# A change to a kernel

A Trainium2 kernel in raw Bass. Each change is traced through the code before it is run; then its result is given, and at the end why.

## The inputs

From the reference program:

~~~python
kernel_name = 'mk_adaln_attn_ffn_d1_seqx_r4_448bc6'
~~~

The reference program's inputs, by name, type and shape:

~~~text
x: float32 [32, 64, 1024]
itok_B_3_7: int32 [32]
itok_B_6_15: int32 [32]
L0_cond_weight: float32 [8, 1024, 1024]
L0_attn_w_qkv: float32 [3072, 1024]
L0_attn_q_ln_w: float32 [1024]
L0_attn_q_ln_b: float32 [1024]
L0_attn_k_ln_w: float32 [1024]
L0_attn_k_ln_b: float32 [1024]
L0_attn_w_out: float32 [1024, 1024]
L0_cond2_base_weight: float32 [1024, 1024]
L0_cond2_base_bias: float32 [1024]
L0_cond2_lora_A_w: float32 [32, 16, 1024]
L0_cond2_lora_B_w: float32 [32, 1024, 16]
L0_ffn_W: float32 [1024, 1024]
L0_ffn_b: float32 [1024]
L0_ffn_A: float32 [64, 1024]
L0_ffn_B: float32 [1024, 64]
L0_ffn_gate_w: float32 [4, 1024]
L0_ffn_gate_b: float32 [4]
~~~

## The kernel

This version passes the check below. Parts that the changes do not touch are left out, as marked.

~~~python
from contextlib import ExitStack
import numpy as np
import concourse.bass as bass
from concourse import mybir
ALU = mybir.AluOpType
ACT = mybir.ActivationFunctionType
AX_X = mybir.AxisListType.X
F32 = mybir.dt.float32
F32R = mybir.dt.float32r
I32 = mybir.dt.int32
P = 128
MASKED = -3.0e38
CLIP = 8.0
LN_EPS = 1e-5
QUARTERS = 4
RAW_SLOTS = 8
Q, K, V, O, H, F = range(6)
def adaln_attention_ffn(nc, x, ids_expert, ids_lora, w_cond, w_qkv, q_w, q_b, k_w, k_b, w_out,
                        w_base, b_base, lora_a, lora_b, w_ffn, b_ffn, ffn_a, ffn_b, gate_w, gate_b, out):
    B, S, D = x.shape
    E = w_cond.shape[0]
    KC = D // P
    NT = B * S // P
    PAIRS = NT // 2
    HEADS = 32
    DH = D // HEADS
    QO = D // QUARTERS
    OB = QO // P
    RANK = lora_a.shape[1]
    N_LORA = lora_a.shape[0]
    MAXR = ffn_a.shape[0]
    NG = gate_w.shape[0]
    AG = MAXR + NG
    R2 = 2 * RANK
    FCH = (D + AG) // 3
    assert S * 2 == P and FCH * 3 == D + AG and 4 * R2 == P and 2 * MAXR == P and NG == 4
    assert RAW_SLOTS == KC and E * OB == 2 * RAW_SLOTS and OB == 2 and E == 8
    assert D % 512 == 0 and NT % 2 == 0 and HEADS * S == 2048
    SCALE = float(DH) ** -0.5
    SLOPES = [float(np.float32(1.0) / np.float32(2.0) ** np.float32((h + 1) * 8.0 / HEADS)) for h in range(HEADS)]
    x_rows = x.rearrange("b s d -> (b s) d").rearrange("(t p) d -> t p d", p=P)
    out_rows = out.rearrange("b s d -> (b s) d").rearrange("(t p) d -> t p d", p=P)
    wc_rows = w_cond.rearrange("e (q ob p) i -> q ob e p i", q=QUARTERS, p=P)
    w_rows = {Q: w_qkv[0:D, :], K: w_qkv[D:2 * D, :], V: w_qkv[2 * D:3 * D, :], O: w_out, H: w_base, F: w_ffn}
    lora_b_rows = lora_b.rearrange("n (o p) r -> n p o r", p=P)
    ffn_b_rows = ffn_b.rearrange("(o p) r -> p o r", p=P)
    def dram(name, chunked):
        return nc.dram_tensor(name, (NT, P, KC, P) if chunked else (NT, P, D), F32).ap()
    xT_d = dram("xT_d", True)
    cT_d = dram("cT_d", True)
    tr_d = {Q: dram("qT_d", True), K: dram("kT_d", True), V: dram("attT_d", True),
            O: dram("x1T_d", True), H: dram("hT_d", True)}
    x1_d = dram("x1_d", False)
    act_src = {Q: cT_d, K: cT_d, V: cT_d, O: tr_d[V], H: tr_d[O], F: tr_d[H]}
    with ExitStack() as ctx:
        def sb(name, shape, dt=F32, scope=ctx):
            return scope.enter_context(nc.sbuf_tensor(name, shape, dt))
        def sem(name):
            return ctx.enter_context(nc.semaphore(name))
        def sem2(name):
            return [sem(f"{name}{u}") for u in range(2)]
        ident = sb("ident", [P, P])
        ids_sb = sb("ids_sb", [1, 2 * B], I32)
        ln_cols = sb("ln_cols", [P, 4, KC])
        eps_col = sb("eps_col", [P, 1])
        bn_st = sb("bn_st", [P, 2, 6])
        mean_var = sb("mean_var", [P, 2])
        std_rstd = sb("std_rstd", [P, 2])
        wait_pad = sb("wait_pad", [P, 1])
        seq_mask = sb("seq_mask", [R2, P])
# ... lines 71 to 82 stand in the diff
        w_lo = [sb("w0_lo", [P, KC, D], F32R), sb("w1_lo", [P, KC, AG + D], F32R)]
        act_raw = sb("act_raw", [P, 2, KC, P])
        act_hi = sb("act_hi", [P, 2, KC, P], F32R)
        act_lo = sb("act_lo", [P, 2, KC, P], F32R)
        nat = sb("nat", [P, 2, D])
        aux = sb("aux", [P, 2, D])
        tr_sb = sb("tr_sb", [P, 2, KC, P])
        attn = ExitStack()
        v_bd = sb("v_bd", [P, 2, HEADS // 2, 2 * DH], F32, attn)
        alibi = sb("alibi", [P, HEADS, S], F32, attn)
        pT_sb = sb("pT_sb", [P, 2, 4, P], F32, attn)
        rel = sb("rel", [P, S], F32, attn)
        smax = sb("smax", [P, HEADS], F32, attn)
        ssum = sb("ssum", [P, HEADS], F32, attn)
        attn.close()
        bias_row = sb("bias_row", [P, D])
        la_T = sb("la_T", [P, KC, R2])
        lb_raw = sb("lb_raw", [P, KC, R2])
        lb_parts = sb("lb_parts", [P, KC, 4, R2])
        lb_st = sb("lb_st", [P, D], F32R)
        u_seq = sb("u_seq", [R2, P])
        u_st = sb("u_st", [P, P], F32R)
        a_msk = sb("a_msk", [P, MAXR])
# ... lines 106 to 109 left out
        scores = nat[:, :, :].rearrange("p a n -> p (a n)").rearrange("p (h k) -> p h k", k=S)
# ... lines 111 to 121 left out
        wc_loaded = [sem(f"wc_loaded{s}") for s in range(RAW_SLOTS)]
        wc_turned, wc_hi_ready, wc_lo_ready = (
            [sem(f"{n}{b}") for b in range(4)] for n in ("wc_turned", "wc_hi_ready", "wc_lo_ready"))
        xT_loaded, xs_hi_ready, xs_lo_ready, c_low_ready, c_summed, c_ready, cpair_done, c_turned, cT_ready, cT_stored = (
            sem2(n) for n in ("xT_loaded", "xs_hi_ready", "xs_lo_ready", "c_low_ready", "c_summed", "c_ready",
                              "cpair_done", "c_turned", "cT_ready", "cT_stored"))
        cfirst_done, w_loaded = sem("cfirst_done"), sem("w_loaded")
        w_turned, w_hi_ready, w_lo_ready = (sem2(n) for n in ("w_turned", "w_hi_ready", "w_lo_ready"))
# ... lines 130 to 138 left out
        alibi_step = sem("alibi_step")
# ... lines 140 to 163 left out
        def turns(q, m, s):
            return RAW_SLOTS * q + RAW_SLOTS // 2 * m + s // 2
        def over_phases(eng, before, main, prep, tail, mid):
            for p in (Q, K, V, O, H, F):
# ... lines 168 to 170 left out
                if p != Q:
# ... lines 172 to 199 left out
        def _(sp):
# ... lines 201 to 205 left out
            def load_block(q, m, s):
                if q == QUARTERS:
                    sp.dma_start(wc_raw[:, s, :], w_rows[Q][s * P:(s + 1) * P, :]).then_inc(wc_loaded[s], 16)
                else:
                    sp.dma_start(wc_raw[:, s, :], wc_rows[q, s % OB, (RAW_SLOTS * m + s) // OB, :, :]).then_inc(wc_loaded[s], 16)
            def load_next(q, slots):
                for s in slots:
                    sp.wait_ge(wc_turned[banks(s)[1]], turns(q, 1, s) + 1)
                    load_block(q + 1, 0, s)
            def load_x(t, u):
                sp.dma_start(x_in[:, u, :, :].rearrange("p k n -> p (k n)"),
                             x_rows[bass.ds(t, 1), :, :].rearrange("a p d -> p (a d)")).then_inc(x_loaded[u], 16)
            def load_xT(q, t, i, u):
                sp.wait_ge(xs_lo_ready[u], PAIRS * q + i)
                sp.wait_ge(xT_stored[u], 16 * PAIRS)
                sp.dma_start(x_tr[:, u, :, :].rearrange("p k n -> p (k n)"),
                             xT_d[bass.ds(t, 1), :, :, :].rearrange("a p k n -> p (a k n)")).then_inc(xT_loaded[u], 16)
            def quarter(q):
                def main(t, j, u):
                    last = isinstance(t, int) and t >= NT - 2
                    if q == 0:
                        if not last:
                            sp.wait_ge(x_turned, t + 1)
                            load_x(t + 2, u)
                        sp.wait_ge(x_copied_a, t + 1)
                        sp.wait_ge(x_copied_v, t + 1)
                        sp.dma_start(xT_d[bass.ds(t, 1), :, :, :].rearrange("a p k n -> p (a k n)"),
                                     x_tr[:, u, :, :].rearrange("p k n -> p (k n)")).then_inc(xT_stored[u], 16)
                    elif not last:
# ... lines 235 to 240 stand in the diff
                    sp.wait_ge(cT_ready[u], PAIRS * q + j + 1)
                    sp.dma_start(cT_d[bass.ds(t, 1), :, OB * q:OB * q + OB, :].rearrange("a p k n -> p (a k n)"),
                                 cT_sb[:, u, :, :].rearrange("p k n -> p (k n)")).then_inc(cT_stored[u], 16)
                for s in range(RAW_SLOTS):
                    sp.wait_ge(wc_turned[banks(s)[1]], turns(q, 0, s) + 1)
# ... lines 246 to 260 stand in the diff
                    sp.dma_start(w_raw[0:MAXR, :], ffn_a).then_inc(w_loaded, 16)
                    sp.dma_start(w_raw[MAXR:AG, :], gate_w).then_inc(w_loaded, 16)
                elif p == O:
                    for g in range(4):
                        src = w_out.rearrange("n (c g d) -> n g c d", g=4, d=DH)[bass.ds(b * P, P), g, :, :]
                        sp.dma_start(w_raw[:, g * KC * DH:(g + 1) * KC * DH].rearrange("p (c d) -> p c d", d=DH), src).then_inc(w_loaded, 16)
                else:
                    sp.dma_start(w_raw[:, :], w_rows[p][bass.ds(b * P, P), :]).then_inc(w_loaded, 16)
            def load_act(p, t, i, u):
                sp.wait_ge(act_lo_ready[u], uses(p, i))
                if p == H and not (isinstance(t, int) and t < 2):
# ... lines 272 to 277 stand in the diff
                    sp.wait_ge(tr_stored[u], 16 * (uses(O, i) + 1))
                if p == F:
                    sp.wait_ge(tr_stored[u], 16 * (uses(H, i) + 1))
                sp.dma_start(act_raw[:, u, :, :].rearrange("p k n -> p (k n)"),
                             act_src[p][bass.ds(t, 1), :, :, :].rearrange("a p k n -> p (a k n)")).then_inc(act_loaded[u], 16)
            def load_lora(t):
                adapters = [sp.value_load(ids_sb[0:1, bass.ds(B + 2 * t + s, 1)], min_val=0, max_val=N_LORA - 1) for s in range(2)]
                sp.wait_ge(lb_split, 4 * t)
                sp.wait_ge(la_turned, t)
                for s, n in enumerate(adapters):
                    if s:
                        sp.wait_ge(la_loaded, 32 * t + 16)
                        sp.wait_ge(lb_loaded, 32 * t + 16)
                    sp.dma_start(aux[s * RANK:(s + 1) * RANK, 0, :],
                                 lora_a[bass.ds(n, 1), :, :].rearrange("a r i -> (a r) i")).then_inc(la_loaded, 16)
                    sp.dma_start(lb_raw[:, :, s * RANK:(s + 1) * RANK],
                                 lora_b_rows[bass.ds(n, 1), :, :, :].rearrange("a p o r -> p (a o) r")).then_inc(lb_loaded, 16)
            def before(p):
                if p == H:
                    for u in range(2):
                        sp.wait_ge(turned[u], uses(V, PAIRS))
                    sp.dma_start(bias_row[:, :], b_base.partition_broadcast(P)).then_inc(bias_h_in, 16)
                    sp.wait_ge(acc_free[1], NT * O + NT - 1)
                    load_lora(0)
# ... lines 302 to 309 left out
            def main(p, t, i, u):
                last = isinstance(t, int) and t == NT - 1
                if not last:
                    load_act(p, t + 1, i + u, 1 - u)
                elif p != F:
                    load_act(p + 1, 0, 0, 0)
                if p == V:
                    if isinstance(t, int) and t == 0:
                        for w in range(2):
                            sp.wait_ge(tr_stored[w], 16 * uses(K, 0))
                    sp.wait_ge(scores_done, 4 * t)
                    sp.wait_ge(tr_stored[u], 16 * (uses(K, i) + 1))
                    for n, (dst, src, s) in enumerate(((q_in, tr_d[Q], q_loaded), (k_in, tr_d[K], k_loaded))):
                        sp.dma_start(aux[:, n, :], src[bass.ds(t, 1), :, :, :].rearrange("a p k n -> p (a k n)")).then_inc(s, 16)
                if p == O:
                    if isinstance(t, int) and t == 0:
                        sp.wait_ge(scores_done, 4 * NT)
                    sp.wait_ge(acc_free[1], NT * O + t - 1)
                    sp.dma_start(aux[:, u, :], x_rows[bass.ds(t, 1), :, :].rearrange("a p d -> p (a d)")).then_inc(res_loaded[u], 16)
                if p == H and not last:
                    load_lora(t + 1)
                if p == F:
                    if isinstance(t, int) and t == 0:
                        sp.wait_ge(la_turned, NT)
                    if not (isinstance(t, int) and t < 2):
                        sp.wait_ge(acc_free[2], t - 1)
                    sp.wait_ge(x1_stored[u], 16 * PAIRS)
                    sp.dma_start(aux[:, u, :], x1_d[bass.ds(t, 1), :, :].rearrange("a p d -> p (a d)")).then_inc(res_loaded[u], 16)
            def prep(p, b):
                if p != F:
                    load_w(p + 1, b)
            def tail(p, t, i, u):
                if p == F:
                    for c in range(3):
                        sp.wait_ge(acc_free[c], (NT * F if c < 2 else 0) + t + 1)
                    sp.dma_start(out_rows[bass.ds(t, 1), :, :].rearrange("a p d -> p (a d)"), nat[:, u, :]).then_inc(out_stored[u], 16)
                    return
                if p == O:
                    for c in range(2):
                        sp.wait_ge(acc_free[c], NT * O + t + 1)
                    sp.dma_start(x1_d[bass.ds(t, 1), :, :].rearrange("a p d -> p (a d)"), nat[:, u, :]).then_inc(x1_stored[u], 16)
# ... lines 351 to 357 stand in the diff
                sp.wait_ge(x1_stored[u], 16 * PAIRS)
                sp.wait_ge(tr_stored[u], 16 * PAIRS * 5)
                sp.wait_ge(xT_stored[u], 16 * PAIRS)
        @block.tensor
        def _(pe):
            pe.wait_ge(ident_ready, 2)
            pe.wait_ge(ids_in, 32)
            def turn_x(t, i, u):
                pe.wait_ge(x_loaded[u], 16 * i + 16)
                if not (isinstance(t, int) and t == 0):
                    pe.wait_ge(x_copied_a, t)
                    pe.wait_ge(x_copied_v, t)
                for k in range(KC):
                    last = nc.tensor.transpose(xps[2 + k // 4][:, k % 4 * P:(k % 4 + 1) * P], x_in[:, u, k, :], ident[:, :])
                last.then_inc(x_turned, 1)
            def quarter(q):
                def turn_blocks(m):
                    for s in range(RAW_SLOTS):
                        pe.wait_ge(wc_loaded[s], 16 * (2 * q + m + 1))
                        for h, b in enumerate(banks(s)):
                            if not (q == 0 and isinstance(m, int) and m == 0 and s < 2):
                                pe.wait_ge(wc_lo_ready[b], turns(q, m, s))
                            for k in range(4):
                                last = nc.tensor.transpose(xps[b][:, k * P:(k + 1) * P],
                                                           wc_raw[:, s, (4 * h + k) * P:(4 * h + k + 1) * P], ident[:, :])
                            last.then_inc(wc_turned[b], 1)
                def main(t, j, u):
                    experts = [pe.value_load(ids_sb[0:1, bass.ds(2 * t + s, 1)], min_val=0, max_val=E - 1) for s in range(2)]
                    if q == 0 and not (isinstance(t, int) and t == NT - 1):
                        turn_x(t + 1, j + u, 1 - u)
                    pe.wait_ge(xs_hi_ready[u], PAIRS * q + j + 1)
                    pe.wait_ge(xs_lo_ready[u], PAIRS * q + j + 1)
                    for s, e in enumerate(experts):
                        if not (q == 0 and isinstance(t, int) and t == 0):
                            pe.wait_ge(c_summed[s], NT * q + t)
                        for k in range(KC):
                            last = nc.tensor.matmul(
                                acc[s][:, :], x_st[:, u, k, s, :, :].rearrange("p a n -> p (a n)"),
                                wc[:, bass.ds(e, 1), k, :, :].rearrange("p e a n -> p (e a n)"),
                                start=(k == 0), stop=(k == KC - 1))
                        last.then_inc(cpair_done[u] if s else cfirst_done, 1)
                def tail(t, j, u):
                    pe.wait_ge(c_ready[u], PAIRS * q + j + 1)
                    pe.wait_ge(cT_ready[u], PAIRS * q + j)
                    for ob in range(OB):
                        last = nc.tensor.transpose(wps[u][:, ob * P:(ob + 1) * P], c_sum[:, u, 0, ob * P:(ob + 1) * P], ident[:, :])
                    last.then_inc(c_turned[u], 1)
                turn_blocks(0)
                turn_blocks(1)
                for b in range(4):
                    pe.wait_ge(wc_lo_ready[b], turns(q + 1, 0, 0))
                if q == 0:
                    turn_x(0, 0, 0)
                over_tiles(pe, main, tail)
            for q in range(QUARTERS):
                quarter(q)
            for w in range(2):
                pe.wait_ge(cT_ready[w], QUARTERS * PAIRS)
            def turn_w(p, b):
                rows = AG if isinstance(b, int) and b == KC else P
                extra = 16 if rows == AG else 0
                if p == Q:
                    pe.wait_ge(wc_loaded[b], 16 * (2 * QUARTERS + 1))
                else:
                    pe.wait_ge(w_loaded, 16 * loads(p, b) + extra)
                raw = wc_raw[:, b, :] if p == Q else w_raw[0:rows, :]
                for h in range(2):
                    if not (p == Q and b == 0):
# ... lines 426 to 429 left out
                    last.then_inc(w_turned[h], 1)
# ... lines 431 to 465 left out
            def main(p, t, i, u):
# ... lines 467 to 494 left out
                if isinstance(t, int) and t == 0:
                    pe.wait_ge(fb_lo, 2)
                for c in range(3):
                    first = AG if c == 0 else 0
                    for n, w in enumerate((w_hi[0], w_lo[0])):
                        last = nc.tensor.matmul(acc3[c][:, first:FCH], aT_st[:, :], w[:, 0, c * FCH + first - AG:(c + 1) * FCH - AG],
# ... lines 501 to 505 left out
            def tail(p, t, i, u):
                if p == F:
                    return
                if p == V:
                    pe.wait_ge(acc_free[1], NT * V + t + 1)
                    pe.wait_ge(tr_ready[1 - u], uses(V, i + u))
# ... lines 512 to 519 left out
                    def weigh_v(g):
                        pe.wait_ge(pT_ready[g % 2], 2 * t + g // 2 + 1)
                        for n in range(4):
                            hp = 4 * g + n
                            for s in range(2):
                                col = hp // 2 % 4 * P + s * S
                                last = nc.tensor.matmul(xps[2 + hp // 8][S * (hp % 2):S * (hp % 2) + S, col:col + S],
                                                        v_bd[:, s, hp, :], pT_sb[:, g % 2, n, s * S:(s + 1) * S], start=True, stop=True)
# ... lines 528 to 535 left out
                if p in (Q, K):
# ... lines 537 to 543 left out
                if p == O and isinstance(t, int) and t == NT - 1:
# ... lines 545 to 550 left out
            def mid(p, t, i, u):
                if p == H and isinstance(t, int) and t == 0:
                    pe.wait_ge(tr_ready[1], uses(O, PAIRS))
                if p == H and not (isinstance(t, int) and t == NT - 1):
                    turn_lora(t + 1)
                if p != V:
# ... lines 557 to 559 left out
                if isinstance(t, int) and t == 0:
                    for w in range(2):
                        pe.wait_ge(tr_ready[w], uses(V, 0))
                else:
                    pe.wait_ge(tr_ready[1 - u], uses(V, i + u))
                pe.wait_ge(scores_biased, 4 * t)
                for c in range(KC):
                    for g in range(4):
                        rows = slice(DH * g, DH * g + DH)
                        for s in range(2):
                            last = nc.tensor.matmul(xps[g][s * S:(s + 1) * S, c * S:(c + 1) * S],
                                                    q_in[rows, c, s * S:(s + 1) * S], k_in[rows, c, s * S:(s + 1) * S],
# ... lines 572 to 574 left out
            for b in range(KC):
                turn_w(Q, b)
            over_phases(pe, before, main, prep, tail, mid)
        @block.scalar
        def _(act):
            act.wait_ge(consts_ready, 1)
            def quarter(q):
                def copy_x(t, i, u):
                    act.wait_ge(x_turned, t + 1)
                    if not (isinstance(t, int) and t < 2):
                        act.wait_ge(xs_lo_ready[u], i)
                        act.wait_ge(xT_stored[u], 16 * i)
                    nc.scalar.activation(x_tr[:, u, 0:4, :].rearrange("p k n -> p (k n)"), xps[2][:, :], ACT.Copy).then_inc(x_copied_a, 1)
                def split_hi(q, t, i, u):
# ... lines 589 to 594 left out
                    if not (q == 0 and isinstance(t, int) and t < 2):
                        act.wait_ge(cpair_done[u], PAIRS * q + i)
                    nc.scalar.activation(x_st[:, u, :, :, 0, :], x_tr[:, u, :, :].rearrange("p k (s n) -> p k s n", s=2),
                                         ACT.Copy).then_inc(xs_hi_ready[u], 1)
                def main(t, j, u):
                    if not (isinstance(t, int) and t == NT - 1):
                        split_hi(q, t + 1, j + u, 1 - u)
                    elif q < QUARTERS - 1:
                        split_hi(q + 1, 0, 0, 0)
                    for s in range(2):
                        if s:
                            act.wait_ge(cpair_done[u], PAIRS * q + j + 1)
                        else:
                            act.wait_ge(cfirst_done, NT * q + t + 1)
                        if not (q == 0 and isinstance(t, int) and t == 0):
                            act.wait_ge(c_summed[s], NT * q + t)
                        nc.scalar.activation(c_low[:, s, :, :].rearrange("p a n -> p (a n)"), acc[s][S:P, :], ACT.Copy).then_inc(c_low_ready[s], 1)
                def tail(t, j, u):
                    act.wait_ge(c_turned[u], PAIRS * q + j + 1)
                    act.wait_ge(cT_stored[u], 16 * (PAIRS * q + j))
                    nc.scalar.activation(cT_sb[:, u, :, :].rearrange("p o n -> p (o n)"), wps[u][:, 0:QO], ACT.Copy).then_inc(cT_ready[u], 1)
                def copy_blocks(m):
                    for s in range(RAW_SLOTS):
# ... lines 618 to 621 left out
                if q > 0:
                    for w in range(2):
                        act.wait_ge(cpair_done[w], PAIRS * q)
# ... lines 625 to 629 left out
            def split_w(p, b):
                r = p % 2
                last_block = isinstance(b, int) and b == KC
                n, off = (AG, 0) if last_block else (P, AG if p == F else 0)
                if p == Q and b == 0:
                    for w in range(2):
                        act.wait_ge(cpair_done[w], PAIRS * QUARTERS)
                if isinstance(b, int) and b == 0 and p >= 1:
                    for w in range(2):
                        act.wait_ge(acc_done[1][w], uses(p - 1, 0))
                for h in range(2):
                    act.wait_ge(w_turned[h], blocks(p, b) + 1)
                    cols = slice(0, AG) if last_block else bass.ds(off + b * P, P)
                    nc.scalar.activation(w_hi[r][:, 4 * h:4 * h + 4, cols],
                                         wps[h][:, :].rearrange("p (k n) -> p k n", k=4)[:, :, 0:n], ACT.Copy).then_inc(w_hi_ready[h], 1)
            def split_act(p, t, i, u):
                act.wait_ge(act_loaded[u], 16 * (uses(p, i) + 1))
                if p == F and not (isinstance(i, int) and i == 0):
                    act.wait_ge(acc_done[2][u], i)
                else:
                    act.wait_ge(acc_done[1][u], uses(p, i))
                nc.scalar.activation(act_hi[:, u, :, :], act_raw[:, u, :, :], ACT.Copy).then_inc(act_hi_ready[u], 1)
# ... lines 652 to 672 left out
            def main(p, t, i, u):
                if not (isinstance(t, int) and t == NT - 1):
                    split_act(p, t + 1, i + u, 1 - u)
                elif p != F:
                    split_act(p + 1, 0, 0, 0)
                if p in (Q, K):
# ... lines 679 to 689 left out
            def tail(p, t, i, u):
                if p == F:
                    return
                if p == V:
                    for g in range(4):
# ... lines 695 to 697 left out
                        elif g == 0:
                            act.wait_ge(pT_used[0], 2 * t)
                        elif not (isinstance(t, int) and t == 0):
                            act.wait_ge(turned[1 - u], uses(V, i + u))
                        nc.scalar.activation(pT_sb[:, g % 2, :, :].rearrange("p a n -> p (a n)"), xps[g % 2][:, :], ACT.Copy).then_inc(pT_ready[g % 2], 1)
                act.wait_ge(turned[u], uses(p, i) + 1)
                act.wait_ge(tr_stored[u], 16 * uses(p, i))
                if p in (Q, K):
                    for k in range(KC):
                        last = nc.scalar.activation(tr_sb[:, u, k, :], xps[2 * u + k // 4][:, k % 4 * P:(k % 4 + 1) * P], ACT.Identity,
                                                    scale=ln_cols[:, 2 * p, k:k + 1], bias=ln_cols[:, 2 * p + 1, k:k + 1])
                else:
                    a = {V: 2, O: 2 * u, H: 0}[p]
                    for h in range(2):
                        last = nc.scalar.activation(tr_sb[:, u, 4 * h:4 * h + 4, :].rearrange("p k n -> p (k n)"), xps[a + h][:, :], ACT.Copy)
                last.then_inc(tr_ready[u], 1)
            def mid(p, t, i, u):
                if p == H and not (isinstance(t, int) and t == NT - 1):
                    copy_a(t + 1)
                    copy_b(t + 1, i + u, 1 - u)
                if p != V:
                    return
                for g in range(4):
                    act.wait_ge(shifted, 4 * t + g + 1)
                    part = scores[:, 8 * g:8 * g + 8, :]
                    nc.scalar.activation(part, part, ACT.Exp).then_inc(exp_ready, 1)
# ... lines 724 to 732 stand in the diff
            dve.wait_ge(cols_in, 64)
            nc.vector.tensor_scalar(ln_cols[:, 0:2, :], ln_cols[:, 0:2, :], SCALE, None, ALU.mult).then_inc(cols_scaled, 1)
            def quarter(q):
                def copy_x(t, i, u):
                    dve.wait_ge(x_turned, t + 1)
                    if not (isinstance(t, int) and t < 2):
                        dve.wait_ge(xs_hi_ready[u], i)
                        dve.wait_ge(xs_lo_ready[u], i)
                        dve.wait_ge(xT_stored[u], 16 * i)
                    nc.vector.tensor_copy(x_tr[:, u, 4:8, :].rearrange("p k n -> p (k n)"), xps[3][:, :]).then_inc(x_copied_v, 1)
                def split_lo(q, t, i, u):
                    if q == 0:
                        copy_x(t, i, u)
                        dve.wait_ge(x_copied_v, t + 1)
                    dve.wait_ge(xs_hi_ready[u], PAIRS * q + i + 1)
                    nc.vector.tensor_tensor(x_st[:, u, :, :, 1, :], x_tr[:, u, :, :].rearrange("p k (s n) -> p k s n", s=2),
                                            x_st[:, u, :, :, 0, :].bitcast(F32), ALU.subtract).then_inc(xs_lo_ready[u], 1)
                def main(t, j, u):
                    if not (isinstance(t, int) and t == NT - 1):
                        split_lo(q, t + 1, j + u, 1 - u)
                    elif q < QUARTERS - 1:
                        split_lo(q + 1, 0, 0, 0)
                    for s in range(2):
                        dve.wait_ge(c_low_ready[s], NT * q + t + 1)
                        dve.wait_ge(c_turned[u], PAIRS * q + j)
                        nc.vector.tensor_tensor(c_sum[s * S:(s + 1) * S, u, :, :].rearrange("p a n -> p (a n)"), acc[s][0:S, :],
                                                c_low[:, s, :, :].rearrange("p a n -> p (a n)"), ALU.add).then_inc(c_summed[s], 1)
                def copy_blocks(m):
                    for s in range(RAW_SLOTS):
                        for h, b in enumerate(banks(s)):
                            dve.wait_ge(wc_hi_ready[b], turns(q, m, s) + 1)
                            hi, lo = (wc[:, 4 * m + s // OB, 4 * h:4 * h + 4, a, s % OB * P:(s % OB + 1) * P] for a in range(2))
                            nc.vector.tensor_tensor(lo, xps[b][:, :].rearrange("p (k n) -> p k n", k=4),
                                                    hi.bitcast(F32), ALU.subtract).then_inc(wc_lo_ready[b], 1)
                copy_blocks(0)
                copy_blocks(1)
                if q == 0:
                    split_lo(0, 0, 0, 0)
                over_tiles(dve, main, nothing)
            for q in range(QUARTERS):
                quarter(q)
            def split_w(p, b):
                r = p % 2
                last_block = isinstance(b, int) and b == KC
                n, off = (AG, 0) if last_block else (P, AG if p == F else 0)
                for h in range(2):
                    dve.wait_ge(w_hi_ready[h], blocks(p, b) + 1)
                    cols = slice(0, AG) if last_block else bass.ds(off + b * P, P)
# ... lines 781 to 803 left out
            def main(p, t, i, u):
                if p in (Q, K):
# ... lines 806 to 820 left out
                    nc.vector.tensor_scalar(nat[:, u, :], nat[:, u, :], mean_var[:, 0:1], std_rstd[:, 1:2],
                                            ALU.subtract, ALU.mult).then_inc(nat_ready[u], 1)
                if p == V:
                    if isinstance(t, int) and t == 0:
                        dve.wait_ge(alibi_step, HEADS + 5)
                    else:
                        dve.wait_ge(turned[1 - u], uses(V, i + u))
                    for c in range(2):
                        dve.wait_ge(acc_done[c][u], uses(p, i) + 1)
                        heads = acc[c][:, :].rearrange("p (a two g d) -> p g a two d", two=2, g=4, d=DH)
                        for s in range(2):
                            pairs = v_bd[:, s, :, :].rearrange("p (g m) d -> p g m d", g=4)
                            for two in range(2):
                                last = nc.vector.tensor_scalar(pairs[two * S:(two + 1) * S, :, 2 * c:2 * c + 2, two * DH:(two + 1) * DH],
                                                               heads[s * S:(s + 1) * S, :, :, two, :], CLIP, -CLIP, ALU.min, ALU.max)
                        last.then_inc(acc_free[c], 1)
                if p == O:
                    dve.wait_ge(turned[u], uses(p, i))
                    if isinstance(t, int) and t == 0:
# ... lines 840 to 842 left out
                    for c in range(2):
                        dve.wait_ge(acc_done[c][u], uses(p, i) + 1)
                        part = (slice(None), u, slice(c * 512, (c + 1) * 512))
                        nc.vector.tensor_tensor(nat[part], acc[c][:, :], aux[part], ALU.add).then_inc(acc_free[c], 1)
                if p == H:
                    dve.wait_ge(u_done, t + 1)
                    nc.vector.tensor_tensor(u_seq[:, :], xps[2][0:R2, 256:256 + P], seq_mask[:, :], ALU.mult).then_inc(u_masked, 1)
                    dve.wait_ge(u_masked, t + 1)
                    if not (isinstance(t, int) and t == 0):
# ... lines 852 to 862 left out
                if p == F:
# ... lines 864 to 867 left out
                    for c in range(3):
                        dve.wait_ge(acc_done[c][u], (uses(p, i) if c < 2 else i) + 1)
                        first = AG if c == 0 else 0
                        part = (slice(None), u, slice(c * FCH + first - AG, (c + 1) * FCH - AG))
                        nc.vector.tensor_tensor(nat[part], acc3[c][:, first:FCH], aux[part], ALU.add).then_inc(acc_free[c], 1)
            def gates(t):
                n = 7 * t
                dve.wait_ge(ag_done, t + 1)
                nc.vector.tensor_tensor(gate[:, 1, :], acc[0][:, MAXR:AG], gate[:, 0, :], ALU.add).then_inc(gate_step, 1)
# ... lines 877 to 883 left out
                nc.vector.tensor_tensor(gate[:, 6, 0:1], gate[:, 5, 0:1], gate[:, 5, 1:2], ALU.mult).then_inc(gate_step, 1)
                dve.wait_ge(gate_step, n + 5)
                nc.vector.tensor_tensor(gate[:, 7, 0:1], gate[:, 6, 0:1], gate[:, 5, 2:3], ALU.mult).then_inc(gate_step, 1)
                dve.wait_ge(gate_step, n + 6)
                nc.vector.tensor_copy(a_msk[:, 0:8], acc[0][:, 0:8])
                nc.vector.tensor_scalar(a_msk[:, 8:16], acc[0][:, 8:16], gate[:, 5, 0:1], None, ALU.mult)
                nc.vector.tensor_scalar(a_msk[:, 16:32], acc[0][:, 16:32], gate[:, 6, 0:1], None, ALU.mult)
                nc.vector.tensor_scalar(a_msk[:, 32:64], acc[0][:, 32:64], gate[:, 7, 0:1], None, ALU.mult).then_inc(gate_step, 1)
# ... lines 892 to 899 left out
            def mid(p, t, i, u):
                if p == H and not (isinstance(t, int) and t == NT - 1):
                    split_b(t + 1)
                if p != V:
                    return
                if isinstance(t, int) and t == 0:
                    for w in range(2):
                        dve.wait_ge(turned[w], uses(V, 0))
                for g in range(4):
                    n, part = 4 * t + g, scores[:, 8 * g:8 * g + 8, :]
                    dve.wait_ge(scores_done, n + 1)
                    nc.vector.tensor_tensor(part, xps[g][:, :].rearrange("p (h k) -> p h k", k=S), alibi[:, 8 * g:8 * g + 8, :], ALU.add).then_inc(scores_biased, 1)
                    dve.wait_ge(scores_biased, n + 1)
                    nc.vector.tensor_reduce(smax[:, 8 * g:8 * g + 8], part, AX_X, ALU.max).then_inc(max_ready, 1)
                    dve.wait_ge(max_ready, n + 1)
                    nc.vector.tensor_tensor(part, part, smax[:, 8 * g:8 * g + 8].unsqueeze(2).to_broadcast([P, 8, S]), ALU.subtract).then_inc(shifted, 1)
                for g in range(4):
                    n, part = 4 * t + g, scores[:, 8 * g:8 * g + 8, :]
                    dve.wait_ge(exp_ready, n + 1)
                    nc.vector.tensor_reduce(ssum[:, 8 * g:8 * g + 8], part, AX_X, ALU.add).then_inc(sum_ready, 1)
                    dve.wait_ge(sum_ready, n + 1)
                    nc.vector.reciprocal(smax[:, 8 * g:8 * g + 8], ssum[:, 8 * g:8 * g + 8]).then_inc(rsum_ready, 1)
                    dve.wait_ge(rsum_ready, n + 1)
                    nc.vector.tensor_tensor(part, part, smax[:, 8 * g:8 * g + 8].unsqueeze(2).to_broadcast([P, 8, S]), ALU.mult).then_inc(probs_ready, 1)
            for b in range(KC):
                split_w(Q, b)
            over_phases(dve, before, main, prep, nothing, mid)
        @block.gpsimd
        def _(pool):
            nc.gpsimd.memset(ident[:, :], 0.0).then_inc(ident_ready, 1)
            nc.gpsimd.memset(eps_col[:, :], LN_EPS).then_inc(consts_ready, 1)
            pool.wait_ge(ident_ready, 1)
            nc.gpsimd.affine_select(out=ident[:, :], in_=ident[:, :], compare_op=ALU.not_equal, fill=1.0, base=0,
                                    pattern=[[-1, P]], channel_multiplier=1).then_inc(ident_ready, 1)
            nc.gpsimd.memset(seq_mask[:, :], 1.0).then_inc(mask_ready, 1)
            pool.wait_ge(mask_ready, 1)
            nc.gpsimd.affine_select(out=seq_mask[:, :].rearrange("r (s n) -> r s n", s=2), in_=seq_mask[:, :].rearrange("r (s n) -> r s n", s=2),
                                    compare_op=ALU.is_ge, fill=0.0, base=0, pattern=[[-RANK, 2], [0, S]], channel_multiplier=1).then_inc(mask_ready, 1)
            pool.wait_ge(mask_ready, 2)
            nc.gpsimd.affine_select(out=seq_mask[:, :].rearrange("r (s n) -> r s n", s=2), in_=seq_mask[:, :].rearrange("r (s n) -> r s n", s=2),
                                    compare_op=ALU.is_ge, fill=0.0, base=RANK - 1, pattern=[[RANK, 2], [0, S]], channel_multiplier=-1).then_inc(mask_ready, 1)
            for q in range(QUARTERS):
                def main(t, j, u):
                    for s in range(2):
# ... lines 944 to 982 stand in the diff
        "L0_cond2_lora_A_w", "L0_cond2_lora_B_w", "L0_ffn_W", "L0_ffn_b", "L0_ffn_A", "L0_ffn_B",
        "L0_ffn_gate_w", "L0_ffn_gate_b"]
def kernel(**inputs):
    import numpy as _np
    import concourse.bacc as _bacc
    from concourse import mybir as _mybir
    from concourse.bass_utils import run_bass_kernel_spmd as _run
    nc = _bacc.Bacc("TRN2", target_bir_lowering=False, num_devices=1)
    arrays, args = {}, []
    for name in _INS:
        a = _np.ascontiguousarray(inputs[name])
        arrays[f"in_{name}"] = a
        args.append(nc.dram_tensor(f"in_{name}", a.shape, _mybir.dt.from_np(a.dtype), kind="ExternalInput").ap())
    args.append(nc.dram_tensor("out_0", inputs["x"].shape, _mybir.dt.float32, kind="ExternalOutput").ap())
    adaln_attention_ffn(nc, *args)
    r = _run(nc, [arrays], core_ids=[0])
    return r.results[0]["out_0"]
~~~

## The check

Each version is built for the chip and then run in the instruction-level simulator with its race detector on. The run must end, and the outputs must be finite and agree with the reference within bounds. A version can fail by a data race, a semaphore race, a deadlock, NaN or inf, wrong values, a read of memory that it has not written, or a refusal by the build. The simulator fills memory that was never written with NaN and refuses most reads of bytes that still belong to an earlier tile.

## Change 1, to the kernel above

~~~diff
--- before.py
+++ after.py
@@ -71,12 +71,13 @@
         w_raw = sb("w_raw", [P, D])
         cond = ExitStack()
         wc = sb("wc", [P, E, KC, 2, QO], F32R, cond)
-        wc_raw = sb("wc_raw", [P, RAW_SLOTS, D], F32, cond)
+        c_sum = sb("c_sum", [P, 2, 2, QO], F32, cond)
+        over_w = sb("over_w", [P, 2 * KC * (D + D + AG) - 2 * E * KC * QO - 4 * QO], F32, cond)
         x_in = sb("x_in", [P, 2, KC, P], F32, cond)
         x_tr = sb("x_tr", [P, 2, KC, P], F32, cond)
         x_st = sb("x_st", [P, 2, KC, 2, 2, S], F32R, cond)
+        wc_raw = sb("wc_raw", [P, RAW_SLOTS, D], F32, cond)
         c_low = sb("c_low", [S, 2, 2, QO], F32, cond)
-        c_sum = sb("c_sum", [P, 2, 2, QO], F32, cond)
         cT_sb = sb("cT_sb", [P, 2, OB, P], F32, cond)
         cond.close()
         w_hi = [sb("w0_hi", [P, KC, D], F32R), sb("w1_hi", [P, KC, AG + D], F32R)]
@@ -235,6 +236,8 @@
                         load_xT(q, t + 2, j + 1, u)
                     if last and q < QUARTERS - 1:
                         load_xT(q + 1, u, 0, u)
+                    if q == QUARTERS - 1 and isinstance(t, int) and t == NT - 1:
+                        load_act(Q, 0, 0, 0)
                     if isinstance(t, int):
                         load_next(q, {0: (2, 3), NT - 3: (4, 5), NT - 2: (6,), NT - 1: (7,)}[t])
                 def tail(t, j, u):
@@ -246,15 +249,6 @@
                     load_block(q, 1, s)
                 load_next(q, (0, 1))
                 over_tiles(sp, main, tail)
-            for s in range(RAW_SLOTS):
-                load_block(0, 0, s)
-                if s < 2:
-                    load_x(s, s)
-            for q in range(QUARTERS):
-                quarter(q)
-            for u in range(2):
-                sp.wait_ge(cT_stored[u], 16 * QUARTERS * PAIRS)
-                sp.wait_ge(w_turned[u], KC)
             def load_w(p, b):
                 sp.wait_ge(w_turned[1], blocks(p, b))
                 if isinstance(b, int) and b == KC:
@@ -272,6 +266,8 @@
                     sp.wait_ge(u_done, t - 1)
                 if p == F:
                     sp.wait_ge(u_done, NT)
+                if p == Q and isinstance(t, int) and t == 0:
+                    sp.wait_ge(cT_stored[0], 16 * (PAIRS * (QUARTERS - 1) + 1))
                 if p == O:
                     sp.wait_ge(tr_stored[u], 16 * (uses(V, i) + 1))
                 if p == H:
@@ -351,7 +347,15 @@
                 sp.wait_ge(tr_ready[u], uses(p, i) + 1)
                 sp.dma_start(tr_d[p][bass.ds(t, 1), :, :, :].rearrange("a p k n -> p (a k n)"),
                                tr_sb[:, u, :, :].rearrange("p k n -> p (k n)")).then_inc(tr_stored[u], 16)
-            load_act(Q, 0, 0, 0)
+            for s in range(RAW_SLOTS):
+                load_block(0, 0, s)
+                if s < 2:
+                    load_x(s, s)
+            for q in range(QUARTERS):
+                quarter(q)
+            for u in range(2):
+                sp.wait_ge(cT_stored[u], 16 * QUARTERS * PAIRS)
+                sp.wait_ge(w_turned[u], KC)
             over_phases(sp, before, main, prep, tail, nothing)
             for u in range(2):
                 sp.wait_ge(out_stored[u], 16 * PAIRS)
@@ -724,9 +728,11 @@
             act.wait_ge(cols_scaled, 1)
             for q in range(QUARTERS):
                 quarter(q)
+            for w in range(2):
+                act.wait_ge(xs_lo_ready[w], QUARTERS * PAIRS)
+            split_act(Q, 0, 0, 0)
             for b in range(KC):
                 split_w(Q, b)
-            split_act(Q, 0, 0, 0)
             over_phases(act, before, main, prep, tail, mid)
         @block.vector
         def _(dve):
@@ -944,39 +950,46 @@
                         pool.wait_ge(c_summed[s], NT * q + t + 1)
                     nc.gpsimd.tensor_tensor(c_sum[:, u, 0, :], c_sum[:, u, 0, :], c_sum[:, u, 1, :], ALU.add).then_inc(c_ready[u], 1)
                 over_tiles(pool, main, nothing)
-            for u in range(2):
-                pool.wait_ge(cT_stored[u], 16 * QUARTERS * PAIRS)
-                pool.wait_ge(w_turned[u], KC)
             def split_act(p, i, u):
                 pool.wait_ge(act_hi_ready[u], uses(p, i) + 1)
                 nc.gpsimd.tensor_tensor(act_lo[:, u, :, :], act_raw[:, u, :, :], act_hi[:, u, :, :].bitcast(F32), ALU.subtract).then_inc(act_lo_ready[u], 1)
-            def build_alibi():
-                nc.gpsimd.memset(v_bd[:, :, :, :], 0.0).then_inc(alibi_step, 1)
-                for s in range(2):
-                    pool.wait_ge(alibi_step, s + 1)
-                    nc.gpsimd.iota(rel[s * S:(s + 1) * S, :], pattern=[[1, S]], base=0, channel_multiplier=-1,
-                                   allow_small_or_imprecise_dtypes=True).then_inc(alibi_step, 1)
-                pool.wait_ge(alibi_step, 3)
-                for n in range(HEADS):
-                    nc.gpsimd.tensor_scalar(alibi[:, n, :], rel[:, :], SLOPES[4 * (n % 8) + n // 8], None, ALU.mult).then_inc(alibi_step, 1)
-                for s in range(2):
+            def build_alibi(part):
+                if part == 0:
+                    nc.gpsimd.memset(v_bd[:, :, :, :], 0.0).then_inc(alibi_step, 1)
+                    for s in range(2):
+                        pool.wait_ge(alibi_step, s + 1)
+                        nc.gpsimd.iota(rel[s * S:(s + 1) * S, :], pattern=[[1, S]], base=0, channel_multiplier=-1,
+                                       allow_small_or_imprecise_dtypes=True).then_inc(alibi_step, 1)
+                elif part < 3:
+                    pool.wait_ge(alibi_step, 3)
+                    for n in range((part - 1) * HEADS // 2, part * HEADS // 2):
+                        nc.gpsimd.tensor_scalar(alibi[:, n, :], rel[:, :], SLOPES[4 * (n % 8) + n // 8], None, ALU.mult).then_inc(alibi_step, 1)
+                else:
+                    s = part - 3
                     pool.wait_ge(alibi_step, HEADS + 3 + s)
                     rows = alibi[s * S:(s + 1) * S, :, :]
                     nc.gpsimd.affine_select(out=rows, in_=rows, compare_op=ALU.is_ge, fill=MASKED, base=0,
                                             pattern=[[0, HEADS], [-1, S]], channel_multiplier=1).then_inc(alibi_step, 1)
-                pool.wait_ge(alibi_step, HEADS + 5)
             def main(p, t, i, u):
                 if not (isinstance(t, int) and t == NT - 1):
                     split_act(p, i + u, 1 - u)
                 elif p != F:
                     split_act(p + 1, 0, 0)
+                if p == Q and isinstance(t, int) and t == NT - 1:
+                    build_alibi(0)
+                if p == K and isinstance(t, int):
+                    build_alibi(1 if t == 0 else 2)
+                if p == V and isinstance(t, int) and t == 0:
+                    build_alibi(3)
+                    build_alibi(4)
                 if p == F:
                     if isinstance(t, int) and t == 0:
                         pool.wait_ge(bias_f_in, 16)
                     pool.wait_ge(res_loaded[u], 16 * (PAIRS + i + 1))
                     nc.gpsimd.tensor_tensor(aux[:, u, :], aux[:, u, :], bias_row[:, :], ALU.add).then_inc(xb_ready, 1)
+            for w in range(2):
+                pool.wait_ge(cpair_done[w], QUARTERS * PAIRS)
             split_act(Q, 0, 0)
-            build_alibi()
             over_phases(pool, nothing, main, nothing, nothing, nothing)
 _INS = ["x", "itok_B_3_7", "itok_B_6_15", "L0_cond_weight", "L0_attn_w_qkv", "L0_attn_q_ln_w", "L0_attn_q_ln_b",
         "L0_attn_k_ln_w", "L0_attn_k_ln_b", "L0_attn_w_out", "L0_cond2_base_weight", "L0_cond2_base_bias",
~~~

### Trace

1. Hunks in order.
- SBUF: `c_sum` moves up, the pad `over_w` is added, `wc_raw` moves behind `x_st`.
- SP: `load_act(Q, 0, 0, 0)` moves into the last quarter's main at t = NT-1.
- SP: the conditioning driver block is cut out.
- SP: a new wait on `cT_stored[0]` for Q tile 0.
- SP: the driver block returns before `over_phases`, with its `cT_stored` and `w_turned` waits.
- ACT: new waits on `xs_lo_ready`; `split_act(Q, 0, 0, 0)` goes before `split_w(Q, b)`.
- Pool: waits on `cT_stored` and `w_turned` go, `cpair_done` waits come; `build_alibi` is cut into five parts; the final `alibi_step` wait goes.

2. Sizes. `HEADS * S == 2048` gives S = 64, `RAW_SLOTS == KC` gives KC = 8 and D = 1024; QO = 256, AG = 68. The tensors after `cond.close()` reuse the same bytes. Offsets in floats from `wc`, laid end to end:
- Early: `wc` 0–32768, `c_sum` –33792, `over_w` (33856 − 32768 − 1024 = 64) –33856, `x_in` –35904, `x_tr` –37952, `x_st` –42048, `wc_raw` –50240, `c_low` –51264, `cT_sb` –51776.
- Late: `w_hi`, `w_lo` 2·(8192 + 8736) = 33856, `act_raw` –35904, `act_hi` –37952, `act_lo` –40000, `nat` –42048, `aux` –44096, `tr_sb` –46144, `v_bd` –48192, `alibi` –50240, `pT_sb` –51264, `rel` –51328, `smax`, `ssum` –51392.

So `act_raw` = `x_in`, `act_hi` = `x_tr`, `act_lo` = `x_st[:, 0]`, `nat` = `x_st[:, 1]`, `aux` to `alibi` = `wc_raw`, and `rel` lies in `cT_sb[:, 0]`.

3. Space. The early layout takes 51776·4 = 207104 B, up 256 B. The tensors before it: 512 + 128 + 4 + 48 + 8 + 8 + 4 + 512 + 4096 = 5320 B, plus `ids_sb` at 8·B bytes. Sum: 212424 + 8·B. The Trainium skill, page "SBUF — State Buffer", puts the usable space at about 208 KiB, about 212,800 B, leaving about 400 B for `ids_sb` and the padding. B is 32, so `ids_sb` takes 256 B, but the padding is not printed, so a refusal is neither shown nor fully excluded.

4. The early load. Is `cT_d[0]` complete? Tile 0 has u = 0, and its quarter-3 store is number 3·PAIRS + 1 on `cT_stored[0]`, matching `16 * (PAIRS * (QUARTERS - 1) + 1)`. The Trainium skill, page "DMA: Bandwidth & Descriptors", warns that two DMAs in flight on one semaphore can fill each other's count. Here each store waits on `cT_ready[u]`, which ACT raises only after `act.wait_ge(cT_stored[u], 16 * (PAIRS * q + j))`, so one store per u is in flight and the value is unambiguous. SP issued that store in an earlier tail, so the wait is met. The target `act_raw[:, 0]` is `x_in[:, 0]`, last read by `turn_x` in quarter 0; SP passed `sp.wait_ge(x_copied_a, t + 1)` for every t, and `copy_x` follows `x_turned`. `load_act` is defined by the time `quarter(q)` is now called.

5. ACT's early split writes `act_hi[:, 0]` over `x_tr[:, 0]`. `split_lo` raises `xs_lo_ready[u]` once per tile, PAIRS per quarter, so QUARTERS·PAIRS is the final count. Each follows `xs_hi_ready`, which covers ACT's own read. The quarter-0 stores from `x_tr` are covered by `sp.wait_ge(xT_stored[u], 16 * PAIRS)` ahead of the reloads. Can ACT hang on `act_loaded[0]` before `split_w`? The load needs only step 4's wait and the first-use `act_lo_ready[0]` value, neither of which comes from `split_w`; SP then goes on to `load_next(q, (7,))`. No cycle forms.

6. Pool's first split writes `act_lo[:, 0]` over `x_st[:, 0]`. The matmuls reading `x_st` end in `cpair_done[u]`, and `pool.wait_ge(cpair_done[w], QUARTERS * PAIRS)` takes the final value for both u. Its reads of `act_raw` and `act_hi` follow `act_hi_ready[0]`, so both are written under those names first.

7. Other moved aliases. `c_sum` lies in the tail of `w_lo[1]`. Its last readers are the PE transposes in `tail`; PE passes `cT_ready[w]` at QUARTERS·PAIRS before any `turn_w`, and DVE's `split_w` waits `w_hi_ready`, which follows `w_turned`. `tr_sb` over `wc_raw` slots 2–3 is written after ACT's `split_w(Q, b)` has waited `w_turned` for all eight blocks. `nat` is first written from Q-phase PE results, which lie behind the same PE waits; those DVE lines are left out. Each printed chain holds.

8. Pool's dropped waits. Without `w_turned` and `cT_stored`, can `memset(v_bd...)` or the `alibi` writes hit `wc_raw` slots 4–7 while PE transposes them, or the iota hit `cT_sb` while a store reads it? Part 0 runs at Q, t = NT-1, after `split_act(p + 1, 0, 0)` has waited `act_hi_ready[0]` for K tile 0. ACT's split waited `act_loaded[0]`, and SP issued that load inside `over_phases`, after `sp.wait_ge(cT_stored[u], 16 * QUARTERS * PAIRS)` and `sp.wait_ge(w_turned[u], KC)`. Both old waits are therefore inherited through SP and ACT.

9. `alibi_step` by hand. Part 0: memset → 1, wait 1, iota → 2, wait 2, iota → 3. Part 1 (K, t = 0): wait 3, heads 0–15 → 19. Part 2: wait 3, already met, heads 16–31 → 35. Part 3: wait 35 → 36. Part 4: wait 36 → 37. DVE waits HEADS + 5 = 37, the final value. This count needs phase K to hand out exactly two integer tiles, 0 and one more; a third would repeat part 2, push the count past 35 early and leave the waits for 35, 36 and 37 too low. The body of `over_phases` is left out. The quarters use `over_tiles` with four integer tiles, a different driver; the printed phase callbacks test their own t only against NT-1 or values below 2.

10. Parts 3 and 4 now run in V at t = 0. Does DVE's `dve.wait_ge(alibi_step, HEADS + 5)` close a cycle? Pool first needs `act_hi_ready[1]` for V tile 1. ACT's split needs `act_loaded[1]`, loaded first in SP's main, and `acc_done[1][1]` from the last K tile. None of these needs DVE's V main. That wait precedes DVE's writes of `v_bd`, and PE's tail waits `acc_free[1]` before `weigh_v`, so the zeros are in place. DVE reads `alibi` in `mid`, which carries no `alibi_step` wait and relies on following main; the order of the two is in the omitted driver. The removed closing wait guarded only later Pool work, whose printed lines do not read `alibi`.

11. Legality. No new instruction type or PSUM operand appears; Pool's operands are all SBUF, and `over_w` has a positive size and is never accessed.

12. Weighing. No printed line yields a race, a hang or an unwritten read. The open points, in order of when they would be met: the tight SBUF total at build, then the number of integer tiles in phase K. The riskiest new access is Pool's iota into `rel` over `cT_sb`, closed by `sp.wait_ge(cT_stored[u], 16 * QUARTERS * PAIRS)` through `act_loaded` and `act_hi_ready`. The version is expected to pass.

Verdict before the run: it passes the check (chance of passing: 76 in 100).

### Result

The version failed with a data race.

~~~text
RaceCondition: Serialization hazard (Pool instruction with Q7 core 0 writing SBUF partitions 64-79 then Pool instruction with Q7 core 4 writing SBUF partitions 64-79): the earlier instruction is Pool instruction #95 and engine Pool is only synchronized with Pool instructions through #94 when the current instruction issues; two Q7 cores both reading, or both writing, the same 16 SBUF partitions at the same time can corrupt data and hang the Pool engine (seen on trn2 hardware). Make the Pool engine wait for the earlier instruction's completion before it issues the current one.
Earlier instruction:
I-11292 :  PL Iota wait:S[alibi_step]>=2 out=[dt.float32@rel_set+4096:[[64, 64], [1, 64]]] pattern=[[1, 64]] base=0 channel_multiplier=-1  update:S[alibi_step]++1
Current instruction:
I-11294 :  PL TensorTensor wait:S[act_hi_ready1]>=9 out=[dt.float32r@act_lo_set+1024:[[2048, 128], [1, 1024]]] in=[dt.float32@act_raw_set+1024:[[2048, 128], [1, 1024]], dt.float32@act_hi_set+1024:[[2048, 128], [1, 1024]]] op=AluOpType.subtract  update:S[act_lo_ready1]++1
~~~

## Trying a fix

The message pairs Pool #95, the iota waiting for `alibi_step` 2, with the act_lo subtraction waiting for `act_hi_ready1` 9. In `build_alibi(0)` the second iota starts at partition 64, so core 0 writes 64-79. Its increment brings the count to 3, but Pool's next instruction is `split_act` for K tile 1, over 128 partitions, where core 4 owns 64-79. Its wait, on ACT's increment, does not cover the second iota. Cutting `build_alibi` into parts left `pool.wait_ge(alibi_step, 3)` in part 1, behind that `split_act`. Deleting `pool.wait_ge(alibi_step, HEADS + 5)` opens the same gap after part 4's `affine_select` on `alibi[64:128]`. The repair puts Pool waits for 3 and 37 directly after these two instructions; there they leave the partition shapes and the spread over phases unchanged.

~~~diff
--- before.py
+++ after.py
@@ -961,4 +961,5 @@
                         nc.gpsimd.iota(rel[s * S:(s + 1) * S, :], pattern=[[1, S]], base=0, channel_multiplier=-1,
                                        allow_small_or_imprecise_dtypes=True).then_inc(alibi_step, 1)
+                    pool.wait_ge(alibi_step, 3)
                 elif part < 3:
                     pool.wait_ge(alibi_step, 3)
@@ -983,4 +984,5 @@
                     build_alibi(3)
                     build_alibi(4)
+                    pool.wait_ge(alibi_step, HEADS + 5)
                 if p == F:
                     if isinstance(t, int) and t == 0:
~~~

Both Pool instructions that start at partition 64 now finish before a 128-partition one follows. The counts are Pool's own, 3 and 37, already issued before each wait, so neither wait can close a cycle. Full-width instructions keep one core per partition group. Memory is unchanged. What remains is a fault the first one hid: phase K must hand out exactly two integer tiles, and the moved aliases must hold in left-out lines. A pass is the likelier outcome. Chance of passing: 85 in 100.

The patched version passed the check.

The run confirms that the patch cures the fault in the simulator; the patched version was not run on a chip. It gives up only the overlap of each partition-64 write with the Pool instruction behind it. The wait for 37 was not tested alone, so the sentence that its deletion "opens the same gap" is not proven. ACT's later split, which Pool's next subtraction waits for, may already follow DVE's wait for `HEADS + 5` through `shifted`, and the order of those callbacks is in the left-out driver. Calling the subtraction "K tile 1" rests on the left-out driver and `uses`, so it is likely. The pass shows no fault from the forecast's open points.

## Why change 1 failed

The message's rule decides: two Q7 cores must not both read, or both write, the same 16 SBUF partitions at once, even in different tensors. The Trainium skill, page "GPSIMD Engine Reference", agrees that consecutive Pool instructions are no barrier between cores. Before the change, a wait for 3 directly followed the iotas and a wait for `HEADS + 5` the last select. The message reports the hazard seen on trn2 hardware; no chip run is shown.

The trace in hindsight. Step 9 stopped short. Its counts are right, but it read "wait 2, iota → 3. Part 1 (K, t = 0): wait 3" without asking what Pool issues between the two parts. The printed `main` calls `split_act` before `build_alibi`, and the iota's next neighbour on Pool was never examined.

Step 10 said "The removed closing wait guarded only later Pool work, whose printed lines do not read `alibi`". It assumed that only shared bytes need ordering on Pool; the patched version restores that wait. Step 12 named the same iota as the riskiest access but tested only its alias over `cT_sb`. Its sentence "No printed line yields a race, a hang or an unwritten read" is therefore false.

The two open points of step 12, the space total and the integer tiles of phase K, did not stop the patched version, which keeps both as they were.

To carry over. When a block of Pool instructions is cut up and spread among other Pool work, compare the start partitions of the operands of Pool instructions that are now neighbours (here `iota` and `affine_select` on rows 64–127, each next to work from partition 0). Where different cores would both read, or both write, the same 16 partitions, check that Pool is still ordered after the earlier instruction's completion, by a wait on its semaphore or through another engine, even where the two touch different tensors.
